# A change to a kernel

A Trainium2 kernel in Tile for eight cores. Each change is traced through the code before it is run; then its result is given, and at the end why.

## The inputs

From the reference program:

~~~python
kernel_name = 'mk_perceiver_d1_seqx_r2_476550'
~~~

The reference program's inputs, by name, type and shape, before any split over the cores:

~~~text
x: bfloat16 [1, 512, 512]
ctx_1024: bfloat16 [1, 8192, 512]
L0_xattn_in_proj_weight: bfloat16 [1536, 512]
L0_xattn_in_proj_bias: bfloat16 [1536]
L0_xattn_out_proj_weight: bfloat16 [512, 512]
L0_xattn_out_proj_bias: bfloat16 [512]
L0_attn_in_proj_weight: bfloat16 [1536, 512]
L0_attn_in_proj_bias: bfloat16 [1536]
L0_attn_out_proj_weight: bfloat16 [512, 512]
L0_attn_out_proj_bias: bfloat16 [512]
L0_ffn_W_gate: bfloat16 [512, 8]
L0_ffn_W_in: bfloat16 [8, 512, 2048]
L0_ffn_b_in: bfloat16 [8, 2048]
L0_ffn_W_out: bfloat16 [8, 2048, 512]
L0_ffn_b_out: bfloat16 [8, 512]
~~~

## The kernel

This version passes the check below. Parts that the changes do not touch are left out, as marked.

~~~python
from concourse import mybir
import concourse.bass as bass
F32 = mybir.dt.float32
BF = mybir.dt.bfloat16
I32 = mybir.dt.int32
U32 = mybir.dt.uint32
AF = mybir.ActivationFunctionType
OP = mybir.AluOpType
AX = mybir.AxisListType
ET = mybir.EngineType
PSUM = bass.MemoryType.PSUM
GROUPS = [list(range(8))]
SCALE = 1.0 / float(32.0 ** 0.5)
EPS = 1e-5
BIG = 4096.0
def input_shard_spec():
    return {}
def kernel(tc, ins, outs):
    nc = tc.nc
    V, A, G, T, S = nc.vector, nc.scalar, nc.gpsimd, nc.tensor, nc.sync
# ... lines 21 to 23 left out
    x_in = ins["x"][0]
    with (
        tc.tile_pool(name="cst", bufs=1) as cst,
        tc.tile_pool(name="wk", bufs=2) as wk,
        tc.tile_pool(name="ps", bufs=1, space=PSUM) as ps,
    ):
        def psS():
            return ps.tile([128, 3, 512], F32, tag="S", name="S", bufs=2)
        def psM():
            return ps.tile([128, 512], F32, tag="M", name="M", bufs=1)
        def psMb():
            return ps.tile([128, 8, 128], BF, tag="M", name="Mb", bufs=1)
        def psA():
            return ps.tile([128, 512], F32, tag="acc", name="acc", bufs=1)
        iotaJ = cst.tile([128, 128], F32, name="iotaJ")
        G.iota(iotaJ[:], [[1, 128]], base=0, channel_multiplier=0, allow_small_or_imprecise_dtypes=True)
        iotaP = cst.tile([128, 1], F32, name="iotaP")
        G.iota(iotaP[:], [[0, 1]], base=0, channel_multiplier=1, allow_small_or_imprecise_dtypes=True)
        mhalf = cst.tile([128, 1], F32, name="mhalf")
        G.memset(mhalf[:], -0.5)
        onesb = cst.tile([128, 128], BF, name="onesb")
# ... lines 45 to 53 stand in the diff
        WvT = cst.tile([128, 4, 512], BF, name="WvT")
        cT = cst.tile([128, 4, 1024], BF, name="cT")
        bqk = cst.tile([128, 2, 4], BF, name="bqk")
        bv_bc = cst.tile([128, 512], BF, name="bv_bc")
        with tc.manual_schedule(engines={ET.SP, ET.Activation}):
            S.dma_start_transpose(WkT[:, :, 0:128], xw[512:640, :])
            A.dma_start(out=xs[:, 0], in_=x_in[0:128, :])
            S.dma_start_transpose(WqT[:, :, 0:128], xw[0:128, :])
            A.dma_start(out=xs[:, 1], in_=x_in[128:256, :])
            pid_s = S.partition_id()
            S.dma_start_transpose(cT[:, :, 0:512], ctx[bass.ds(pid_s * 1024, 512), :])
            A.dma_start(out=bqk[:], in_=xbias[0:1024].rearrange("(s c p) -> p s c", p=128, s=2), allow_slow_non_contiguous=True)
            S.dma_start_transpose(cT[:, :, 512:1024], ctx[bass.ds(pid_s * 1024 + 512, 512), :])
            A.dma_start(out=xs[:, 2:4], in_=x_in[256:512, :].rearrange("(t p) e -> p t e", p=128))
            A.dma_start(out=bv_bc[:], in_=xbias[1024:1536].unsqueeze(0).to_broadcast([128, 512]))
            dmy = cst.tile([1, 1], F32, name="dmy")
            A.activation(dmy[:], onesb[0:1, 0:1], AF.Exp)
            S.dma_start_transpose(WvT[:], xw[1024:1536, :])
            S.dma_start_transpose(WkT[:, :, 128:512], xw[640:1024, :])
            S.dma_start_transpose(WqT[:, :, 128:512], xw[128:512, :])
            Wo2Tr = cst.tile([128, 4, 64], BF, name="Wo2Tr")
            S.dma_start_transpose(Wo2Tr[:], ins["L0_attn_out_proj_weight"][bass.ds(pid_s * 64, 64), :])
            xT = wk.tile([128, 4, 512], BF, name="xT", tag="bigB", bufs=1)
# ... lines 77 to 82 stand in the diff
            bv2 = cst.tile([128, 4], BF, name="bv2")
            for j in range(4):
                S.dma_start(out=Wv2[32 * j:32 * j + 32, :], in_=aw[j])
            bo_col = cst.tile([128, 4], BF, name="bo_col")
            S.dma_start(out=bo_col[:], in_=ins["L0_xattn_out_proj_bias"].rearrange("(c p) -> p c", p=128), allow_slow_non_contiguous=True)
            Won = wk.tile([128, 4, 512], BF, name="Won", tag="bigA", bufs=1)
            S.dma_start(out=Won[:], in_=ins["L0_xattn_out_proj_weight"].rearrange("(c p) h -> p c h", p=128))
            for j in range(4):
                S.dma_start(out=bv2[32 * j:32 * j + 32, :], in_=ab[j], allow_slow_non_contiguous=True)
            Wo2n = wk.tile([128, 4, 512], BF, name="Wo2n", bufs=1)
            S.dma_start(out=Wo2n[:], in_=ins["L0_attn_out_proj_weight"].rearrange("(c p) v -> p c v", p=128))
            bo2_col = cst.tile([128, 4], BF, name="bo2_col")
            S.dma_start(out=bo2_col[:], in_=ins["L0_attn_out_proj_bias"].rearrange("(c p) -> p c", p=128), allow_slow_non_contiguous=True)
            bo2r = cst.tile([1, 64], BF, name="bo2r")
            S.dma_start(out=bo2r[:], in_=ins["L0_attn_out_proj_bias"][bass.ds(pid_s * 64, 64)].unsqueeze(0))
            bo_row = cst.tile([1, 512], BF, name="bo_row")
            S.dma_start(out=bo_row[:], in_=ins["L0_xattn_out_proj_bias"][:].unsqueeze(0))
            Wg = cst.tile([128, 4, 8], BF, name="Wg")
            S.dma_start(out=Wg[:], in_=ins["L0_ffn_W_gate"].rearrange("(c p) e -> p c e", p=128))
            rowb = cst.tile([1, 512], BF, name="rowb")
            S.dma_start(out=rowb[:], in_=ins["L0_ffn_b_out"][bass.ds(pid_s, 1), :])
            b_in = cst.tile([1, 2048], BF, name="b_in")
            S.dma_start(out=b_in[:], in_=ins["L0_ffn_b_in"][bass.ds(pid_s, 1), :])
            Win = cst.tile([128, 4, 2048], BF, name="Win")
            S.dma_start(out=Win[:], in_=ins["L0_ffn_W_in"][bass.ds(pid_s, 1)].rearrange("o (c p) m -> p (o c) m", p=128))
            Wout = cst.tile([128, 16, 512], BF, name="Wout")
            S.dma_start(out=Wout[:], in_=ins["L0_ffn_W_out"][bass.ds(pid_s, 1)].rearrange("o (m p) d -> p (o m) d", p=128))
        pid_v = V.partition_id()
        def rsqrt(var, n):
            v = wk.tile([128, n], F32, name="rs_v", tag=f"rs_v{n}")
            V.tensor_scalar(v[:], var, EPS, None, OP.add)
            yi = wk.tile([128, n], I32, name="rs_i", tag=f"rs_i{n}")
            V.tensor_scalar(yi[:], v[:].bitcast(I32), -0.5, float(0x5F3759DF), OP.mult, OP.add)
            y = yi[:].bitcast(F32)
            for _ in range(2):
                t = wk.tile([128, n], F32, name="rs_t", tag=f"rs_t{n}")
                if n == 1:
                    V.scalar_tensor_tensor(t[:], y, v[:], y, OP.mult, OP.mult)
                else:
                    V.tensor_tensor(t[:], y, y, OP.mult)
                    V.tensor_tensor(t[:], t[:], v[:], OP.mult)
                V.tensor_scalar(t[:], t[:], -0.5, 1.5, OP.mult, OP.add)
                y2 = wk.tile([128, n], F32, name="rs_y", tag=f"rs_y{n}", bufs=3)
                V.tensor_tensor(y2[:], y, t[:], OP.mult)
                y = y2[:]
            return y
        def layernorm(dst, src, pool=False):
            st = wk.tile([128, 6], F32, name="bn_s", bufs=4)
            V.bn_stats(st[:], src)
            mv = wk.tile([128, 2], F32, name="bn_m", bufs=4)
            V.bn_aggr(mv[:], st[:])
            if pool:
                ve = wk.tile([128, 1], F32, name="bn_e", bufs=4)
                V.tensor_scalar(ve[:], mv[:, 1:2], EPS, None, OP.add)
                rt = wk.tile([128, 1], F32, name="bn_r", bufs=4)
                G.tensor_tensor(rt[:], ve[:], mhalf[:], OP.pow)
                r = rt[:]
            else:
                r = rsqrt(mv[:, 1:2], 1)
            V.tensor_scalar(dst, src, mv[:, 0:1], r, OP.subtract, OP.mult)
        def transpose4(src, name, eng=None):
            pt = psMb()
            for c in range(4):
                T.transpose(pt[:, c], src[:, c * 128:(c + 1) * 128], ident[:])
            dst = wk.tile([128, 4, 128], BF, name=name)
            V.tensor_copy(dst[:], pt[:, 0:4])
            return dst
        xnT = cst.tile([128, 4, 512], BF, name="xnT")
        KT = cst.tile([128, 4, 1024], BF, name="KT")
        QT = cst.tile([128, 4, 512], BF, name="QT")
        xn = {}
        def ln_x(t):
            xn[t] = wk.tile([128, 512], BF, name="xn", bufs=4)
            layernorm(xn[t][:], xs[:, t], pool=True)
        def tr_x(t):
            pt = psMb()
            for c in range(4):
                T.transpose(pt[:, c], xn[t][:, c * 128:(c + 1) * 128], ident[:])
            V.tensor_copy(xnT[:, :, t * 128:(t + 1) * 128], pt[:, 0:4])
        def k_proj(g, n):
# ... lines 163 to 174 stand in the diff
        def v_proj(g, n):
            m = psM()
            for k in range(4):
                kt = n * 4 + k
                for c in range(4):
# ... lines 180 to 187 stand in the diff
        def emit_qk(u):
            s = psS()
            n = len(units[u])
            for kt in range(4):
                for b, (qb, g, hf, j) in enumerate(units[u]):
                    k0 = (hf * 4 + kt) * 128
                    T.matmul(s[:, b, kt * 128:(kt + 1) * 128], lhsT=KT[32 * j:32 * j + 32, g, k0:k0 + 128],
                             rhs=QT[32 * j:32 * j + 32, g, qb * 128:(qb + 1) * 128], start=True, stop=True)
            p = wk.tile([128, 3, 512], BF, name="P", bufs=4)
            last_exp[0] = A.activation(p[:, 0:n], s[:, 0:n], AF.Exp, scale=SCALE)
            return p
        def emit_av(p, b, bank):
            qb, g, hf, j = bank
            if hf == 0 and j == 0:
                accs[qb, g] = psA()
            ac = accs[qb, g]
            for kt in range(4):
                T.matmul(ac[:, j * 33:(j + 1) * 33], lhsT=p[:, b, kt * 128:(kt + 1) * 128], rhs=Vaug[:, hf * 4 + kt, 4 * g + j, :],
# ... lines 206 to 228 stand in the diff
                V.bn_stats(st[:], Wv2[:, c])
# ... lines 230 to 236 stand in the diff
                for c in range(4):
                    T.matmul(m[:, ec * 64:(ec + 1) * 64], lhsT=Wv2[:, c, ec * 128:(ec + 1) * 128], rhs=Wo2Tr[:, c, :], start=(c == 0), stop=(c == 3))
            for c in range(4):
# ... lines 240 to 246 stand in the diff
                for c in range(4):
# ... lines 248 to 263 stand in the diff
            V.tensor_copy(f[:], ps_ap[0])
            V.tensor_tensor(f[:], f[:], ps_ap[1], OP.add)
            V.tensor_copy(dst[0], f[:])
            V.tensor_tensor(dst[1], f[:], dst[0], OP.subtract)
        def gate1():
            m = psM()
            for c in range(4):
                T.matmul(m[:, 0:8], lhsT=onesb[:], rhs=Wg[:, c, :], start=(c == 0), stop=(c == 3))
            mean = wk.tile([128, 8], F32, name="wgm", bufs=1)
            V.tensor_scalar(mean[:], m[:, 0:8], 1.0 / 512, None, OP.mult)
            f = wk.tile([128, 4, 8], F32, name="wgf", bufs=1)
            V.tensor_tensor(f[:], Wg[:], mean[:].unsqueeze(1).to_broadcast([128, 4, 8]), OP.subtract)
            V.tensor_copy(GX[:, :, 0:8], f[:])
            V.tensor_tensor(GX[:, :, 8:16], f[:], GX[:, :, 0:8], OP.subtract)
        def gate2():
            m = psM()
            for vc in range(4):
                for c in range(4):
                    T.matmul(m[:, vc * 16:(vc + 1) * 16], lhsT=Wo2n[:, c, vc * 128:(vc + 1) * 128], rhs=GX[:, c, 0:16], start=(c == 0), stop=(c == 3))
            mv = m[:, 0:64].rearrange("p (v e) -> p v e", e=16)
            hilo((TH[:, :, 0:8], TH[:, :, 8:16]), (mv[:, :, 0:8], mv[:, :, 8:16]), [128, 4, 8], "thf")
        def gate3():
            m = psM()
# ... lines 287 to 289 left out
            for c in range(4):
                T.matmul(m[:, 64:80], lhsT=bv2[:, c:c + 1].to_broadcast([128, 128]), rhs=TH[:, c, :], start=(c == 0), stop=False)
            for c in range(4):
                T.matmul(m[:, 64:80], lhsT=bo2_col[:, c:c + 1].to_broadcast([128, 128]), rhs=GX[:, c, 0:16], start=False, stop=(c == 3))
            mv = m[:, 0:64].rearrange("p (v e) -> p v e", e=16)
            hilo((GX[:, :, 16:24], GX[:, :, 24:32]), (mv[:, :, 0:8], mv[:, :, 8:16]), [128, 4, 8], "gxf")
            V.tensor_copy(bcw[:], m[:, 64:72])
            V.tensor_tensor(bcw[:], bcw[:], m[:, 72:80], OP.add)
        def gate4():
            m = psM()
# ... lines 300 to 434 stand in the diff
            qa = 2 * sb
            big = psS()
            for i in range(2):
                for k in range(4):
                    mt = i * 4 + k
                    T.matmul(big[:, i, k * 128:(k + 1) * 128], lhsT=b_in[0:1, mt * 128:(mt + 1) * 128], rhs=onesb[0:1, :], start=(k == 0), stop=False, skip_group_check=True)
            T.matmul(big[:, 2], lhsT=onesb[0:1, :], rhs=rowb[:], start=True, stop=False)
            yield "bias"
# ... lines 443 to 449 stand in the diff
            yield "gather"
            h = wk.tile([128, 16, 128], BF, name="h", tag="bigB", bufs=1)
            def win(g):
                i = g % 2
                for k in range(4):
                    mt = g * 4 + k
                    if g >= 2:
                        T.matmul(big[:, i, k * 128:(k + 1) * 128], lhsT=b_in[0:1, mt * 128:(mt + 1) * 128], rhs=onesb[0:1, :], start=(k == 0), stop=False, skip_group_check=True)
                    for c in range(4):
                        T.matmul(big[:, i, k * 128:(k + 1) * 128], lhsT=Win[:, c, mt * 128:(mt + 1) * 128], rhs=xg[:, c, :], start=False, stop=(c == 3), skip_group_check=True)
                A.activation(h[:, g * 4:g * 4 + 4].rearrange("p k j -> p (k j)"), big[:, i], AF.Gelu)
            def wout(g):
                for k in range(4):
                    mt = g * 4 + k
                    T.matmul(big[:, 2], lhsT=h[:, mt, :], rhs=Wout[:, mt, :], start=False, stop=(mt == 15))
            win(0)
            yield "w0"
            win(1)
            yield "w1"
            wout(0)
            yield "o0"
            win(2)
            yield "w2"
            wout(1)
            yield "o1"
            win(3)
            yield "w3"
            wout(2)
            wout(3)
            yp = wk.tile([128, 512], BF, name="yp")
            A.copy(yp[:, 0:256], big[:, 2, 0:256])
            V.tensor_copy(yp[:, 256:512], big[:, 2, 256:512])
# ... lines 482 to 497 stand in the diff
                T.transpose(pt[:, e], sw[:, e], ident[:])
            st = wk.tile([128, 8, 128], BF, name="st")
            A.copy(st[:, 0:4], pt[:, 0:4])
            V.tensor_copy(st[:, 4:8], pt[:, 4:8])
            selT[qb] = st
        def final(qb, m):
# ... lines 504 to 510 stand in the diff
        def at(step, fn, *args):
# ... lines 512 to 549 stand in the diff
        bo_f = cst.tile([128, 4], F32, name="bo_f")
        ident = cst.tile([128, 128], BF, name="ident")
        tri = cst.tile([128, 128], BF, name="tri")
        with tc.manual_schedule(engines={ET.PE, ET.DVE, ET.Activation, ET.Pool}):
            if True:
                V.tensor_scalar(ident[:], iotaJ[:], iotaP[:], None, OP.is_equal)
                V.tensor_scalar(tri[:], iotaJ[:], iotaP[:], None, OP.is_gt)
                wrm = psA()
                for i in range(40):
                    T.matmul(wrm[:, 0:128], lhsT=onesb[:], rhs=onesb[:], start=True, stop=True)
# ... lines 560 to 562 left out
                def ln_stats(t):
                    st = wk.tile([128, 6], F32, name="bn_s", bufs=4)
                    V.bn_stats(st[:], xs[:, t])
                    mv = wk.tile([128, 2], F32, name="bn_m", bufs=4)
                    V.bn_aggr(mv[:], st[:])
                    ve = wk.tile([128, 1], F32, name="bn_e", bufs=4)
                    V.tensor_scalar(ve[:], mv[:, 1:2], EPS, None, OP.add)
                    rt = wk.tile([128, 1], F32, name="bn_r", bufs=4)
                    G.tensor_tensor(rt[:], ve[:], mhalf[:], OP.pow)
                    rr.append((mv, rt))
                def ln_app(t):
                    V.tensor_scalar(xn[t][:], xs[:, t], rr[t][0][:, 0:1], rr[t][1][:], OP.subtract, OP.mult)
                ln_stats(0)
                ln_stats(1)
                V.tensor_copy(bqf[:], bqk[:])
                ln_app(0)
                ln_app(1)
                for t in range(2):
                    pt = ps.tile([128, 8, 128], BF, tag="M" if t == 0 else "acc", name="Mb", bufs=1)
                    for c in range(4):
                        T.transpose(pt[:, c], xn[t][:, c * 128:(c + 1) * 128], ident[:])
                    V.tensor_copy(xnT[:, :, t * 128:(t + 1) * 128], pt[:, 0:4])
                s0 = psS()
                for c in range(4):
                    T.matmul(s0[:, 0, 0:256], lhsT=WqT[:, c, 0:128], rhs=xnT[:, c, 0:256], start=(c == 0), stop=(c == 3))
                V.tensor_scalar(QT[:, 0, 0:256], s0[:, 0, 0:256], bqf[:, 0, 0:1], None, OP.add)
                for n in range(2):
                    for c in range(4):
                        last_pro[0] = T.matmul(s0[:, 1 + n], lhsT=WkT[:, c, 0:128], rhs=cT[:, c, n * 512:(n + 1) * 512], start=(c == 0), stop=(c == 3))
                    if n == 0:
                        A.activation(KT[:, 0, 0:256], s0[:, 1, 0:256], AF.Identity, bias=bqf[:, 1, 0:1])
                        V.tensor_scalar(KT[:, 0, 256:512], s0[:, 1, 256:512], bqf[:, 1, 0:1], None, OP.add)
                        ptile0 = emit_qk(0)
                    else:
                        V.tensor_scalar(KT[:, 0, 512:1024], s0[:, 2], bqf[:, 1, 0:1], None, OP.add)
                ln_stats(2)
                ln_stats(3)
                ln_app(2)
                ln_app(3)
            if True:
# ... lines 603 to 609 stand in the diff
                        ptile[u] = emit_qk(u)
                    rest = []
                    if u >= 2:
                        todo = list(enumerate(units[u - 2]))
                        while todo:
                            b, bank = todo.pop(0)
                            if emit_av(ptile[u - 2], b, bank):
                                break
                        rest = todo
                    for fn, args in fill.get(u, []):
                        fn(*args)
                    due = [c for c in chains if c[2] is not None and u >= c[0]]
                    due = [c for c in due if c[3]] or due
                    if due and u not in fill:
# ... lines 624 to 668 stand in the diff
            pt = ps.tile([128, 8, 128], BF, tag="acc", name="Mb", bufs=1)
            sel_tr(2, sw2, pt)
            pt = ps.tile([128, 8, 128], BF, tag="M", name="Mb", bufs=1)
            sel_tr(3, sw3, pt)
            final(2, psA()[:])
            final(3, psM()[:])
~~~

## The check

Each version is built for the chip and then run in the instruction-level simulator with its race detector on. The run must end, and the outputs must be finite and agree with the reference within bounds. A version can fail by a data race, a semaphore race, a deadlock, NaN or inf, wrong values, a read of memory that it has not written, or a refusal by the build. The simulator fills memory that was never written with NaN and refuses most reads of bytes that still belong to an earlier tile. Tile gives a tile its slot at its first write; tiles of one tag take their slots in the order in which the code first writes them, while other ready work may be reordered; a deadlock over slots is found when the kernel is built. The race detector takes semaphore waits and drains, with what follows from them, as order. Queue order serves between TensorE's matmuls and transposes, except in the row-tile case below; on another engine it does not order a compute instruction's write after an earlier compute instruction's read, whatever the distance. It also counts as data races, when nothing orders them, two engines on one PSUM bank and 32-partition quadrant, reads included; two matmuls from different row tiles of one tiling mode into one bank and quadrant; and two Pool instructions in which different Q7 cores both read or both write the same 16 partitions, the cores being counted from each operand's start partition. A wait on an engine's compute instruction covers its earlier compute instructions. Most reads of SBUF or PSUM bytes last written under another tensor's name are refused, padding included.

## Change 1, to the kernel above

~~~diff
--- before.py
+++ after.py
@@ -45,9 +45,10 @@
         V.memset(onesb[:], 1.0)
         Vaug = cst.tile([128, 8, 16, 33], BF, name="Vaug")
         G.memset(Vaug[:, :, :, 32:33], 1.0)
-        pay = [cst.tile([128, 532], BF, name=f"pay{q}") for q in range(4)]
-        for q in range(4):
-            G.memset(pay[q][:, 528:532], 0.0)
+        payA = cst.tile([128, 3, 528], BF, name="payA")
+        pay3 = cst.tile([128, 532], BF, name="pay3")
+        G.memset(pay3[:, 528:532], 0.0)
+        pay = [payA[:, 0], payA[:, 1], payA[:, 2], pay3[:]]
         xs = cst.tile([128, 4, 512], BF, name="xs")
         WkT = cst.tile([128, 4, 512], BF, name="WkT")
         WqT = cst.tile([128, 4, 512], BF, name="WqT")
@@ -77,6 +78,9 @@
             S.dma_start_transpose(xT[:], x_in[:, :])
             WoT = cst.tile([128, 4, 512], BF, name="WoT")
             S.dma_start_transpose(WoT[:], ins["L0_xattn_out_proj_weight"][:, :])
+            xs48 = cst.tile([48, 512], BF, name="xs48")
+            for t in range(3):
+                S.dma_start(out=xs48[16 * t:16 * t + 16, :], in_=x_in[bass.ds(pid_s * 16 + 128 * t, 16), :])
             Wv2 = cst.tile([128, 4, 512], BF, name="Wv2")
             aw = ins["L0_attn_in_proj_weight"].rearrange("(c j t d) e -> t j d c e", t=3, d=32, j=4)[2]
             ab = ins["L0_attn_in_proj_bias"].rearrange("(c j t d) -> t j d c", t=3, d=32, j=4)[2]
@@ -163,12 +167,13 @@
             m = psM()
             for c in range(4):
                 T.matmul(m[:], lhsT=WkT[:, c, g * 128:(g + 1) * 128], rhs=cT[:, c, n * 512:(n + 1) * 512], start=(c == 0), stop=(c == 3))
-            V.tensor_scalar(KT[:, g, n * 512:(n + 1) * 512], m[:], bqk[:, 1, g:g + 1], None, OP.add)
-        def q_proj(g, p):
-            m = psM()
-            for c in range(4):
-                T.matmul(m[:, 0:256], lhsT=WqT[:, c, g * 128:(g + 1) * 128], rhs=xnT[:, c, p * 256:(p + 1) * 256], start=(c == 0), stop=(c == 3))
-            V.tensor_scalar(QT[:, g, p * 256:(p + 1) * 256], m[:, 0:256], bqk[:, 0, g:g + 1], None, OP.add)
+            V.tensor_scalar(KT[:, g, n * 512:(n + 1) * 512], m[:], bqf[:, 1, g:g + 1], None, OP.add)
+        def q_proj(g, q0, q1):
+            m = psM()
+            n = (q1 - q0) * 128
+            for c in range(4):
+                T.matmul(m[:, 0:n], lhsT=WqT[:, c, g * 128:(g + 1) * 128], rhs=xnT[:, c, q0 * 128:q1 * 128], start=(c == 0), stop=(c == 3))
+            V.tensor_scalar(QT[:, g, q0 * 128:q1 * 128], m[:, 0:n], bqf[:, 0, g:g + 1], None, OP.add)
         last_pro = [None]
         def after(ins, prev, why):
             tc.add_manual_dep(ins.ins, prev.ins.name, mybir.DependencyInfo(mybir.DependencyClass.NoSync, mybir.DependencyReason.DATA), reason=why)
@@ -180,8 +185,8 @@
                     mm = T.matmul(m[:, k * 128:(k + 1) * 128], lhsT=cT[:, c, kt * 128:(kt + 1) * 128], rhs=WvT[:, c, g * 128:(g + 1) * 128], start=(c == 0), stop=(c == 3))
             V.tensor_tensor(Vaug[:, n * 4:n * 4 + 4, 4 * g:4 * g + 4, 0:32], m[:].rearrange("p (k h d) -> p k h d", d=32, h=4),
                             bv_bc[:, g * 128:(g + 1) * 128].rearrange("p (h d) -> p h d", d=32).unsqueeze(1).to_broadcast([128, 4, 4, 32]), OP.add)
-        banks = [(qb, g, hf, j) for g in range(4) for qb in (0, 1) for hf in range(2) for j in range(4)]
-        banks += [(qb, g, hf, j) for qb in (2, 3) for g in range(4) for hf in range(2) for j in range(4)]
+        banks = [(qb, g, hf, j) for g in range(4) for qb in (0, 1, 2) for hf in range(2) for j in range(4)]
+        banks += [(qb, g, hf, j) for qb in (3,) for g in range(4) for hf in range(2) for j in range(4)]
         units = [banks[i:i + 3] for i in range(0, 128, 3)]
         accs = {}
         last_exp = [None]
@@ -206,23 +211,34 @@
                          start=(hf == 0 and kt == 0), stop=(hf == 1 and kt == 3), skip_group_check=True)
             if hf == 1 and j == 3:
                 av = ac[:, 0:132].rearrange("p (h d) -> p h d", d=33)
-                V.tensor_copy(pay[qb][:, g * 128:(g + 1) * 128].rearrange("p (h d) -> p h d", d=32), av[:, :, 0:32])
-                V.tensor_copy(pay[qb][:, 512 + 4 * g:516 + 4 * g], av[:, :, 32])
-                if g == 3:
-                    gather_partials(qb)
+                ev = (lambda o, i: A.copy(o, i)) if (qb == 3 and g == 3) else (lambda o, i: V.tensor_copy(o, i))
+                ev(pay[qb][:, g * 128:(g + 1) * 128].rearrange("p (h d) -> p h d", d=32), av[:, :, 0:32])
+                ev(pay[qb][:, 512 + 4 * g:516 + 4 * g], av[:, :, 32])
+                if g == 3 and qb == 2:
+                    reduce_own()
+                if g == 3 and qb == 3:
+                    gather_partials(3)
                 return True
             return False
         parts = {}
+        def exchange(out, src, **pat):
+            with tc.collective(replica_groups=GROUPS, shared_outs=[out], sems=1) as cc:
+                (r,) = cc.sems
+                n = cc.remote_dma_broadcast_einops(out, src, remote_sem=r, **pat)
+                cc.wait_inc(r, n, acquire=[out])
+        own8 = []
+        def reduce_own():
+            own8.append(wk.tile([48, 8, 528], BF, name="own8", tag="parts", bufs=3))
+            exchange(own8[0][:], payA[:], rearrange="R (S a) t f -> S (t a) R f")
         def gather_partials(qb):
             every = wk.tile([128, 8, 532], BF, name="parts", tag="parts", bufs=3)
-            with tc.collective(replica_groups=GROUPS, shared_outs=[every[:]], sems=1) as cc:
-                (r,) = cc.sems
-                n = cc.remote_dma_broadcast_einops(every[:], pay[qb][:], remote_sem=r, repeat="R p f -> S p R f")
-                cc.wait_inc(r, n, acquire=[every[:]])
+            exchange(every[:], pay3[:], repeat="R p f -> S p R f")
             parts[qb] = every
-        payW = cst.tile([128, 9, 64], BF, name="payW")
+        payW = cst.tile([128, 6, 64], BF, name="payW")
+        payB = cst.tile([128, 3, 64], BF, name="payB")
+        base48 = cst.tile([48, 8, 64], BF, name="base48")
         WcTr = cst.tile([128, 4, 64], BF, name="WcTr")
-        allW = cst.tile([128, 8, 9, 64], BF, name="allW")
+        allW = cst.tile([128, 8, 6, 64], BF, name="allW")
         def center_v(c):
             if True:
                 st = wk.tile([128, 6], F32, name="bn_s", bufs=4)
@@ -230,7 +246,6 @@
                 mv = wk.tile([128, 2], F32, name="bn_m", bufs=4)
                 V.bn_aggr(mv[:], st[:])
                 V.tensor_scalar(Wv2[:, c], Wv2[:, c], mv[:, 0:1], None, OP.subtract)
-                G.tensor_scalar(xT[:, c], xT[:, c], bo_f[:, c:c + 1], None, OP.add)
         def w_comb():
             m = psM()
             for ec in range(4):
@@ -240,7 +255,7 @@
                 T.matmul(m[:, 256:320], lhsT=bv2[:, c:c + 1].to_broadcast([128, 128]), rhs=Wo2Tr[:, c, :], start=(c == 0), stop=False)
             T.matmul(m[:, 256:320], lhsT=onesb[0:1, :], rhs=bo2r[:], start=False, stop=True)
             V.tensor_copy(WcTr[:], m[:, 0:256].rearrange("p (c f) -> p c f", f=64))
-            V.tensor_copy(payW[:, 8], m[:, 256:320])
+            V.tensor_copy(payW[:, 5], m[:, 256:320])
         def g_comb():
             m = psM()
             for hc in range(4):
@@ -248,16 +263,19 @@
                     T.matmul(m[:, hc * 64:(hc + 1) * 64], lhsT=Won[:, c, hc * 128:(hc + 1) * 128], rhs=WcTr[:, c, :], start=(c == 0), stop=(c == 3))
             for t in range(4):
                 for c in range(4):
-                    T.matmul(m[:, 256 + t * 64:256 + (t + 1) * 64], lhsT=xT[:, c, t * 128:(t + 1) * 128], rhs=WcTr[:, c, :], start=(c == 0), stop=(c == 3))
-            V.tensor_copy(payW[:, 0:8], m[:].rearrange("p (c f) -> p c f", f=64))
-            with tc.collective(replica_groups=GROUPS, shared_outs=[allW[:]], sems=1) as cc:
-                (r,) = cc.sems
-                n = cc.remote_dma_broadcast_einops(allW[:], payW[:], remote_sem=r, repeat="R p a f -> S p R a f")
-                cc.wait_inc(r, n, acquire=[allW[:]])
+                    T.matmul(m[:, 256 + t * 64:256 + (t + 1) * 64], lhsT=xT[:, c, t * 128:(t + 1) * 128], rhs=WcTr[:, c, :], start=(c == 0), stop=False)
+                for c in range(4):
+                    T.matmul(m[:, 256 + t * 64:256 + (t + 1) * 64], lhsT=bo_col[:, c:c + 1].to_broadcast([128, 128]), rhs=WcTr[:, c, :], start=False, stop=(c == 3))
+            V.tensor_copy(payW[:, 0:4], m[:, 0:256].rearrange("p (c f) -> p c f", f=64))
+            V.tensor_copy(payB[:], m[:, 256:448].rearrange("p (c f) -> p c f", f=64))
+            V.tensor_copy(payW[:, 4], m[:, 448:512])
+            exchange(allW[:], payW[:], repeat="R p a f -> S p R a f")
+            exchange(base48[:], payB[:], rearrange="R (S a) t f -> S (t a) R f")
         GX = cst.tile([128, 4, 32], BF, name="GX")
         TH = cst.tile([128, 4, 16], BF, name="TH")
         GO = cst.tile([128, 4, 32], BF, name="GO")
-        lgx = cst.tile([128, 4, 2, 8], F32, name="lgx")
+        lgx = cst.tile([128, 2, 2, 8], F32, name="lgx")
+        x48T = cst.tile([128, 4, 48], BF, name="x48T")
         bcw = cst.tile([128, 8], F32, name="bcw")
         def hilo(dst, ps_ap, shape, name):
             f = wk.tile(shape, F32, name=name, bufs=1)
@@ -300,135 +318,179 @@
             for hc in range(4):
                 for c in range(4):
                     T.matmul(m[:, hc * 32:(hc + 1) * 32], lhsT=Won[:, c, hc * 128:(hc + 1) * 128], rhs=GX[:, c, :], start=(c == 0), stop=(c == 3))
-            for t in range(4):
-                for c in range(4):
-                    T.matmul(m[:, 128 + t * 32:128 + (t + 1) * 32], lhsT=xT[:, c, t * 128:(t + 1) * 128], rhs=GX[:, c, :], start=(c == 0), stop=(c == 3))
+            for t in range(2):
+                n = 48 if t == 0 else 128
+                for c in range(4):
+                    T.matmul(m[0:n, 128 + t * 32:128 + (t + 1) * 32], lhsT=x48T[:, c, :] if t == 0 else xT[:, c, 384:512], rhs=GX[:, c, :], start=(c == 0), stop=False)
+                for c in range(4):
+                    T.matmul(m[0:n, 128 + t * 32:128 + (t + 1) * 32], lhsT=bo_col[:, c:c + 1].to_broadcast([128, n]), rhs=GX[:, c, :], start=False, stop=(c == 3))
             gv = m[:, 0:128].rearrange("p (h k i e) -> p h k i e", h=4, k=2, i=2)
             gd = GO[:].rearrange("p h (k i e) -> p h k i e", k=2, i=2)
             for k in range(2):
                 hilo((gd[:, :, k, 0, :], gd[:, :, k, 1, :]), (gv[:, :, k, 0, :], gv[:, :, k, 1, :]), [128, 4, 8], f"gof{k}")
-            xv = m[:, 128:256].rearrange("p (t k i e) -> p t k i e", t=4, k=2, i=2)
-            for k in range(2):
-                V.tensor_copy(lgx[:, :, k, :], xv[:, :, k, 0, :])
-                V.tensor_tensor(lgx[:, :, k, :], lgx[:, :, k, :], xv[:, :, k, 1, :], OP.add)
-            V.tensor_tensor(lgx[:, :, 0, :], lgx[:, :, 0, :], bcw[:].unsqueeze(1).to_broadcast([128, 4, 8]), OP.add)
-        x2 = cst.tile([128, 4, 512], F32, name="x2")
-        x2n = cst.tile([128, 4, 512], BF, name="x2n")
+            for t in range(2):
+                n = 48 if t == 0 else 128
+                xv = m[0:n, 128 + t * 32:160 + t * 32].rearrange("p (k i e) -> p k i e", k=2, i=2)
+                V.tensor_copy(lgx[0:n, t], xv[:, :, 0, :])
+                V.tensor_tensor(lgx[0:n, t], lgx[0:n, t], xv[:, :, 1, :], OP.add)
+                V.tensor_tensor(lgx[0:n, t, 0, :], lgx[0:n, t, 0, :], bcw[0:n], OP.add)
+        def x48_tr():
+            pt = psMb()
+            for c in range(4):
+                T.transpose(pt[:, c, 0:48], xs48[:, c * 128:(c + 1) * 128], ident[0:48, 0:48])
+            V.tensor_copy(x48T[:], pt[:, 0:4, 0:48])
+        payX = cst.tile([48, 1560], BF, name="payX")
+        allX = cst.tile([128, 3, 1560], BF, name="allX")
+        x2_3 = cst.tile([128, 512], F32, name="x2_3")
+        x2n_3 = cst.tile([128, 512], BF, name="x2n_3")
+        mask_3 = cst.tile([128, 8], BF, name="mask_3")
+        comb_3 = cst.tile([128, 8], F32, name="comb_3")
+        allX2 = allX[:, :, 512:1536].bitcast(F32)
+        allC = allX[:, :, 1544:1560].bitcast(F32)
+        x2 = [allX2[:, 0], allX2[:, 1], allX2[:, 2], x2_3[:]]
+        x2n = [allX[:, t, 0:512] for t in range(3)] + [x2n_3[:]]
+        mask = [allX[:, t, 1536:1544] for t in range(3)] + [mask_3[:]]
+        comb = [allC[:, 0], allC[:, 1], allC[:, 2], comb_3[:]]
         posm = cst.tile([128, 4, 8], F32, name="posm")
-        comb = cst.tile([128, 4, 8], F32, name="comb")
-        mask = cst.tile([128, 4, 8], BF, name="mask")
         sel = cst.tile([128, 4, 128], BF, name="sel")
-        def rs(var, pool):
-            if not pool:
-                return rsqrt(var, 1)
-            ve = wk.tile([128, 1], F32, name="bn_e", bufs=4)
+        def rs(var):
+            n = var.shape[0]
+            ve = wk.tile([n, 1], F32, name=f"bn_e{n}", bufs=4)
             V.tensor_scalar(ve[:], var, EPS, None, OP.add)
-            rt = wk.tile([128, 1], F32, name="bn_r", bufs=4)
-            G.tensor_tensor(rt[:], ve[:], mhalf[:], OP.pow)
+            rt = wk.tile([n, 1], F32, name=f"bn_r{n}", bufs=4)
+            G.tensor_tensor(rt[:], ve[:], mhalf[0:n], OP.pow)
             return rt[:]
         def stats(src):
-            st = wk.tile([128, 6], F32, name="bn_s", bufs=4)
+            n = src.shape[0]
+            st = wk.tile([n, 6], F32, name=f"bn_s{n}", bufs=4)
             V.bn_stats(st[:], src)
-            mv = wk.tile([128, 2], F32, name="bn_m", bufs=4)
+            mv = wk.tile([n, 2], F32, name=f"bn_m{n}", bufs=4)
             V.bn_aggr(mv[:], st[:])
             return mv
-        def chain(qb, tail=False):
+        def x1_mm(xps, n, oT, res):
+            T.matmul(xps, lhsT=onesb[0:1, 0:n], rhs=bo_row[:], start=True, stop=False)
+            T.matmul(xps, lhsT=ident[0:n, 0:n], rhs=res, start=False, stop=False)
+            for c in range(4):
+                T.matmul(xps, lhsT=oT[:, c, :], rhs=WoT[:, c, :], start=False, stop=(c == 3))
+        def u_mm(m, n, oT, base):
+            T.matmul(m, lhsT=ident[0:n, 0:n], rhs=base, start=True, stop=False)
+            for c in range(4):
+                T.matmul(m, lhsT=oT[:, c, :], rhs=allW[:, :, c, :], start=False, stop=(c == 3))
+        def g_mm(g, n, oT):
+            for c in range(4):
+                T.matmul(g[0:n, 0:32], lhsT=oT[:, c, :], rhs=GO[:, c, :], start=(c == 0), stop=(c == 3))
+        def mk_x1b(x1b, xps, n):
+            V.tensor_tensor(x1b.rearrange("p (r f) -> p r f", f=64), xps.rearrange("p (r f) -> p r f", f=64), allW[0:n, :, 5, :], OP.add)
+        def logits(g, n, lx, r1, mdst):
+            gv = g[0:n, 0:32].rearrange("p (k i e) -> p k i e", k=2, i=2)
+            ab = wk.tile([n, 2, 8], F32, name=f"ab{n}", bufs=1)
+            V.tensor_tensor(ab[:], gv[:, :, 0, :], lx, OP.add)
+            V.tensor_tensor(ab[:], ab[:], gv[:, :, 1, :], OP.add)
+            lg = wk.tile([n, 8], F32, name=f"lg{n}", bufs=1)
+            V.scalar_tensor_tensor(lg[:], ab[:, 1, :], r1, ab[:, 0, :], OP.mult, OP.add)
+            mx = wk.tile([n, 8], F32, name=f"mx{n}", bufs=1)
+            V.max(mx[:], lg[:])
+            V.tensor_scalar(mdst, lg[:], mx[:, 1:2], None, OP.is_ge)
+            return lg, mx
+        def weights(lg, mx, r2, msk, cdst, n):
+            sm = wk.tile([n, 1], F32, name=f"sm{n}", bufs=1)
+            V.tensor_tensor(sm[:], mx[:, 0:1], mx[:, 1:2], OP.add)
+            ar = wk.tile([n, 8], F32, name=f"ar{n}", bufs=1)
+            V.tensor_scalar(ar[:], lg[:], 2.0, sm[:], OP.mult, OP.subtract)
+            V.tensor_scalar(ar[:], ar[:], r2, 0.5, OP.mult, OP.mult)
+            th = wk.tile([n, 8], F32, name=f"th{n}", bufs=1)
+            A.activation(th[:], ar[:], AF.Tanh)
+            V.tensor_scalar(th[:], th[:], 0.5, 0.5, OP.mult, OP.add)
+            V.tensor_tensor(cdst, th[:], msk, OP.mult)
+        def positions(qbs):
+            p = psA()
+            off = wk.tile([128, len(qbs), 8], F32, name=f"off{len(qbs)}", bufs=1)
+            for i, qb in enumerate(qbs):
+                second = qb % 2 == 1
+                T.matmul(p[:, i * 8:i * 8 + 8], lhsT=tri[:], rhs=mask[qb], start=True, stop=not second)
+                if second:
+                    T.matmul(p[:, i * 8:i * 8 + 8], lhsT=onesb[:], rhs=mask[qb - 1], start=False, stop=True)
+                V.tensor_scalar(off[:, i], mask[qb], -BIG, BIG, OP.mult, OP.add)
+            V.tensor_tensor(posm[:, qbs[0]:qbs[0] + len(qbs)], p[:, 0:8 * len(qbs)].rearrange("p (i e) -> p i e", e=8), off[:], OP.add)
+            for qb in qbs:
+                V.tensor_scalar(sel[:, qb], iotaJ[:], posm[:, qb, bass.ds(pid_v, 1)], None, OP.is_equal)
+        def chain_own():
+            n = 48
+            ov = wk.tile([48, 528], F32, name="ov", tag="lb", bufs=1)
+            V.tensor_reduce(ov[:], own8[0][:].rearrange("p r f -> p f r"), AX.X, OP.add)
+            rl = wk.tile([48, 16], F32, name="rl48", bufs=1)
+            V.reciprocal(rl[:], ov[:, 512:528])
+            on = wk.tile([48, 512], BF, name="on", bufs=1)
+            V.tensor_tensor(on[:].rearrange("p (h d) -> p h d", d=32), ov[:, 0:512].rearrange("p (h d) -> p h d", d=32), rl[:].unsqueeze(2).to_broadcast([48, 16, 32]), OP.mult)
+            yield 3
+            pt = psMb()
+            for c in range(4):
+                T.transpose(pt[:, c, 0:48], on[:, c * 128:(c + 1) * 128], ident[0:48, 0:48])
+            oT = wk.tile([128, 4, 48], BF, name="oT48", bufs=1)
+            V.tensor_copy(oT[:], pt[:, 0:4, 0:48])
+            yield 1
+            m = psM()
+            xps = m[0:48, :]
+            x1_mm(xps, 48, oT, xs48[:])
+            mv = stats(xps)
+            r1 = rs(mv[:, 1:2])
+            x1b = wk.tile([48, 512], F32, name="x1b48", tag="x1b", bufs=1)
+            mk_x1b(x1b[:], xps, 48)
+            yield 1
+            m = psM()
+            u_mm(m[0:48, :], 48, oT, base48[:])
+            x2o = payX[:, 512:1536].bitcast(F32)
+            V.scalar_tensor_tensor(x2o, m[0:48, :], r1, x1b[:], OP.mult, OP.add)
+            mv2 = stats(x2o)
+            yield 1
+            g = psM()
+            g_mm(g, 48, oT)
+            r2 = rs(mv2[:, 1:2])
+            mo = payX[:, 1536:1544]
+            lg, mx = logits(g, 48, lgx[0:48, 0], r1, mo)
+            V.tensor_scalar(payX[:, 0:512], x2o, mv2[:, 0:1], r2, OP.subtract, OP.mult)
+            weights(lg, mx, r2, mo, payX[:, 1544:1560].bitcast(F32), 48)
+            exchange(allX[:], payX[:], repeat="R (t a) f -> S (R a) t f", sizes={"t": 3})
+        def chain3():
+            qb = 3
             pt = parts[qb]
-            ls = wk.tile([128, 16], F32, name="ls")
+            ls = wk.tile([128, 16], F32, name="ls", bufs=1)
             V.tensor_reduce(ls[:], pt[:, :, 512:528].rearrange("p r h -> p h r"), AX.X, OP.add)
-            rl = wk.tile([128, 16], F32, name="rl")
+            rl = wk.tile([128, 16], F32, name="rl", bufs=1)
             V.reciprocal(rl[:], ls[:])
             rh = wk.tile([128, 512], BF, name="rh", bufs=1)
             V.tensor_copy(rh[:].rearrange("p (h d) -> p h d", d=32), rl[:].unsqueeze(2).to_broadcast([128, 16, 32]))
-            yield 2
-            if tail:
-                big = psS()
-                lps, sps, xps = big[:, 0], big[:, 1], big[:, 2]
-            else:
-                lps = psM()[:]
-            for c in range(4):
-                T.matmul(lps[:, c * 128:(c + 1) * 128], lhsT=rh[:, c * 128:(c + 1) * 128], rhs=ident[:], start=True, stop=True)
-            lb = wk.tile([128, 512], F32, name="lb", bufs=1)
-            if tail:
-                A.copy(lb[:], lps)
-            else:
-                V.tensor_copy(lb[:], lps)
-                yield 1
-                sps = psM()[:]
+            big = psS()
+            lps, sps, xps = big[:, 0], big[:, 1], big[:, 2]
             for c in range(4):
                 for r in range(8):
                     T.matmul(sps[:, c * 128:(c + 1) * 128], lhsT=pt[:, r, c * 128:(c + 1) * 128], rhs=ident[:], start=(r == 0), stop=(r == 7))
                 if c == 1:
-                    yield "hold"
-            oT = wk.tile([128, 4, 128], BF, name="oT")
+                    for cc in range(4):
+                        T.matmul(lps[:, cc * 128:(cc + 1) * 128], lhsT=rh[:, cc * 128:(cc + 1) * 128], rhs=ident[:], start=True, stop=True)
+            lb = wk.tile([128, 512], F32, name="lb", tag="lb", bufs=1)
+            A.copy(lb[:], lps)
+            oT = wk.tile([128, 4, 128], BF, name="oT", bufs=1)
             V.tensor_tensor(oT[:].rearrange("p c q -> p (c q)"), sps, lb[:], OP.mult)
-            yield 1
-            if not tail:
-                xps = psM()[:]
-            T.matmul(xps, lhsT=onesb[0:1, :], rhs=bo_row[:], start=True, stop=False)
-            T.matmul(xps, lhsT=ident[:], rhs=xs[:, qb], start=False, stop=False)
-            for c in range(4):
-                T.matmul(xps, lhsT=oT[:, c, :], rhs=WoT[:, c, :], start=False, stop=(c == 3))
+            yield "o"
+            x1_mm(xps, 128, oT, xs[:, qb])
             mv = stats(xps)
-            x1b = wk.tile([128, 512], F32, name="x1b", bufs=1)
-            def mk_x1b():
-                V.tensor_tensor(x1b[:].rearrange("p (r f) -> p r f", f=64), xps.rearrange("p (r f) -> p r f", f=64), allW[:, :, 8, :], OP.add)
-            if not tail:
-                mk_x1b()
-            r1 = rs(mv[:, 1:2], tail)
-            if not tail:
-                yield 1
-            m = psM()
-            T.matmul(m[:], lhsT=ident[:], rhs=allW[:, :, 4 + qb, :], start=True, stop=False)
-            for c in range(4):
-                T.matmul(m[:], lhsT=oT[:, c, :], rhs=allW[:, :, c, :], start=False, stop=(c == 3))
-            def mk_x2():
-                V.scalar_tensor_tensor(x2[:, qb], m[:], r1, x1b[:], OP.mult, OP.add)
-                return stats(x2[:, qb])
-            if tail:
-                mk_x1b()
-            else:
-                mv2 = mk_x2()
-                yield 1
-            g = psA() if tail else psM()
-            for c in range(4):
-                T.matmul(g[:, 0:32], lhsT=oT[:, c, :], rhs=GO[:, c, :], start=(c == 0), stop=(c == 3))
-            gv = g[:, 0:32].rearrange("p (k i e) -> p k i e", k=2, i=2)
-            ab = wk.tile([128, 2, 8], F32, name="ab")
-            V.tensor_tensor(ab[:], gv[:, :, 0, :], lgx[:, qb], OP.add)
-            V.tensor_tensor(ab[:], ab[:], gv[:, :, 1, :], OP.add)
-            lg = wk.tile([128, 8], F32, name="lg")
-            V.scalar_tensor_tensor(lg[:], ab[:, 1, :], r1, ab[:, 0, :], OP.mult, OP.add)
-            mx = wk.tile([128, 8], F32, name="mx")
-            V.max(mx[:], lg[:])
-            V.tensor_scalar(mask[:, qb], lg[:], mx[:, 1:2], None, OP.is_ge)
-            if tail:
-                mv2 = mk_x2()
-                r2 = rs(mv2[:, 1:2], tail)
-            off = wk.tile([128, 8], F32, name="off")
-            V.tensor_scalar(off[:], mask[:, qb], -BIG, BIG, OP.mult, OP.add)
-            if not tail:
-                yield 1
-            second = qb % 2 == 1
-            p = psA() if tail else psM()
-            T.matmul(p[:, 0:8], lhsT=tri[:], rhs=mask[:, qb], start=True, stop=not second)
-            if second:
-                T.matmul(p[:, 0:8], lhsT=onesb[:], rhs=mask[:, qb - 1], start=False, stop=True)
-            V.tensor_tensor(posm[:, qb], p[:, 0:8], off[:], OP.add)
-            V.tensor_scalar(sel[:, qb], iotaJ[:], posm[:, qb, bass.ds(pid_v, 1)], None, OP.is_equal)
-            if not tail:
-                r2 = rs(mv2[:, 1:2], tail)
-            V.tensor_scalar(x2n[:, qb], x2[:, qb], mv2[:, 0:1], r2, OP.subtract, OP.mult)
-            yield 1
-            sm = wk.tile([128, 1], F32, name="sm")
-            V.tensor_tensor(sm[:], mx[:, 0:1], mx[:, 1:2], OP.add)
-            ar = wk.tile([128, 8], F32, name="ar")
-            V.tensor_scalar(ar[:], lg[:], 2.0, sm[:], OP.mult, OP.subtract)
-            V.tensor_scalar(ar[:], ar[:], r2, 0.5, OP.mult, OP.mult)
-            th = wk.tile([128, 8], F32, name="th")
-            A.activation(th[:], ar[:], AF.Tanh)
-            V.tensor_scalar(th[:], th[:], 0.5, 0.5, OP.mult, OP.add)
-            V.tensor_tensor(comb[:, qb], th[:], mask[:, qb], OP.mult)
+            r1 = rs(mv[:, 1:2])
+            m = psM()
+            u_mm(m[:], 128, oT, allW[:, :, 4, :])
+            g = psA()
+            g_mm(g, 128, oT)
+            x1b = wk.tile([128, 512], F32, name="x1b", tag="x1b", bufs=1)
+            mk_x1b(x1b[:], xps, 128)
+            yield "u"
+            lg, mx = logits(g, 128, lgx[:, 1], r1, mask[qb])
+            V.scalar_tensor_tensor(x2[qb], m[:], r1, x1b[:], OP.mult, OP.add)
+            mv2 = stats(x2[qb])
+            r2 = rs(mv2[:, 1:2])
+            positions([3])
+            V.tensor_scalar(x2n[qb], x2[qb], mv2[:, 0:1], r2, OP.subtract, OP.mult)
+            yield "n"
+            weights(lg, mx, r2, mask[qb], comb[qb], 128)
         yall = {}
         yps = {}
         def moe(sb):
@@ -443,7 +505,7 @@
             m = psM() if sb == 1 else psA()
             for c in range(4):
                 for t in range(2):
-                    T.matmul(m[:, c * 128:(c + 1) * 128], lhsT=x2n[:, qa + t, c * 128:(c + 1) * 128], rhs=sel[:, qa + t], start=(t == 0), stop=(t == 1))
+                    T.matmul(m[:, c * 128:(c + 1) * 128], lhsT=x2n[qa + t][:, c * 128:(c + 1) * 128], rhs=sel[:, qa + t], start=(t == 0), stop=(t == 1))
             xg = wk.tile([128, 4, 128], BF, name="xg")
             A.copy(xg[:, 0:2], m[:, 0:256].rearrange("p (c j) -> p c j", c=2))
             V.tensor_copy(xg[:, 2:4], m[:, 256:512].rearrange("p (c j) -> p c j", c=2))
@@ -482,16 +544,13 @@
             yps[sb] = yp
         def moe_send(sb):
             every = wk.tile([128, 8, 512], BF, name="yall", tag="parts", bufs=3)
-            with tc.collective(replica_groups=GROUPS, shared_outs=[every[:]], sems=1) as cc:
-                (r,) = cc.sems
-                n = cc.remote_dma_broadcast_einops(every[:], yps[sb][:], remote_sem=r, repeat="R p f -> S p R f")
-                cc.wait_inc(r, n, acquire=[every[:]])
+            exchange(every[:], yps[sb][:], repeat="R p f -> S p R f")
             yall[sb] = every
         selT = {}
         def sel_sw(qb):
             sw = wk.tile([128, 8, 128], BF, name="sw", bufs=2)
             for e in range(8):
-                V.tensor_scalar(sw[:, e], iotaJ[:], posm[:, qb, e:e + 1], comb[:, qb, e:e + 1], OP.is_equal, OP.mult)
+                V.tensor_scalar(sw[:, e], iotaJ[:], posm[:, qb, e:e + 1], comb[qb][:, e:e + 1], OP.is_equal, OP.mult)
             return sw
         def sel_tr(qb, sw, pt):
             for e in range(8):
@@ -504,7 +563,7 @@
             for e in range(8):
                 T.matmul(m, lhsT=selT[qb][:, e, :], rhs=yall[qb // 2][:, e, :], start=(e == 0), stop=(e == 7))
             r = wk.tile([128, 512], BF, name="res")
-            V.tensor_tensor(r[:], m, x2[:, qb], OP.add)
+            V.tensor_tensor(r[:], m, x2[qb], OP.add)
             S.dma_start(out=outs[0][0][qb * 128:(qb + 1) * 128, :], in_=r[:])
         nu = len(units)
         fill = {}
@@ -512,38 +571,33 @@
             while step in fill and len(fill[step]) >= 1:
                 step += 1
             fill.setdefault(step, []).append((fn, args))
-        at(0, v_proj, 0, 0)
-        at(1, v_proj, 0, 1)
-        for g in (1, 2, 3):
-            at(5 * g - 3, k_proj, g, 0)
-            at(5 * g - 2, q_proj, g, 0)
-            at(5 * g - 1, k_proj, g, 1)
-            at(5 * g, v_proj, g, 0)
-            at(5 * g + 1, v_proj, g, 1)
+        def many(*fns):
+            for f in fns:
+                f()
         def tr_23():
             tr_x(2)
             tr_x(3)
-        at(17, tr_23)
-        at(18, q_proj, 0, 1)
-        def many(*fns):
-            for f in fns:
-                f()
-        at(19, many, w_comb, gate1)
-        at(20, g_comb)
-        at(21, q_proj, 1, 1)
-        at(22, gate2)
-        at(23, q_proj, 2, 1)
-        at(24, gate3)
-        at(25, q_proj, 3, 1)
-        at(26, gate4)
-        chains = []
-        for q, st in ((0, 25), (1, 29), (2, 39)):
-            chains.append([st, q, chain(q), False])
+        at(0, v_proj, 0, 0)
+        at(1, v_proj, 0, 1)
+        at(2, many, tr_23, lambda: q_proj(0, 2, 4))
+        for g in (1, 2, 3):
+            b0 = 8 * g - 5
+            at(b0, k_proj, g, 0)
+            at(b0 + 1, k_proj, g, 1)
+            at(b0 + 2, q_proj, g, 0, 4)
+            at(b0 + 3, v_proj, g, 0)
+            at(b0 + 4, v_proj, g, 1)
+        at(24, many, w_comb, gate1)
+        at(25, g_comb)
+        at(26, gate2)
+        at(27, x48_tr)
+        at(28, gate3)
+        at(30, gate4)
+        chains = [[36, 0, chain_own(), False]]
         def step_chain(c, u):
             try:
                 r = next(c[2])
-                c[3] = r == "hold"
-                c[0] = u + (1 if c[3] else r)
+                c[0] = u + r
             except StopIteration:
                 c[2] = None
         bqf = cst.tile([128, 2, 4], F32, name="bqf")
@@ -603,7 +657,7 @@
                 ptile = {0: ptile0}
                 for u in range(nu + 2):
                     if u == 9:
-                        V.tensor_copy(bo_f[:], bo_col[:])
+                        pass
                     if 9 <= u < 13:
                         center_v(u - 9)
                     if 0 < u < nu:
@@ -624,45 +678,36 @@
                         step_chain(due[0], u)
                     for b, bank in rest:
                         emit_av(ptile[u - 2], b, bank)
-            while any(c[2] is not None for c in chains[:2]):
-                due = [c for c in chains[:2] if c[2] is not None]
-                step_chain((([c for c in due if c[3]]) or due)[0], 0)
-            c2 = chains[2][2]
-            m0, m1, c3 = moe(0), moe(1), chain(3, tail=True)
+            while chains[0][2] is not None:
+                step_chain(chains[0], 0)
+            m0, m1, c3 = moe(0), moe(1), chain3()
             def go(gen, n=1):
                 for _ in range(n):
                     next(gen, None)
-            if c2 is not None:
-                for _ in range(3):
-                    go(m0)
-                    go(c2)
-                go(m0)
-                go(c2)
-                go(m0)
-                go(c2, 20)
-            else:
-                go(m0, 5)
-            sw0 = sel_sw(0)
-            go(c3)
-            go(c3)
+            positions([0, 1, 2])
+            go(m0, 6)
             go(c3)
             go(m0)
-            go(c3, 20)
+            go(c3)
+            go(m0, 20)
             go(m1)
-            go(m0, 20)
-            sw1 = sel_sw(1)
+            go(c3)
             moe_send(0)
             go(m1)
             go(m1)
+            go(c3)
+            sw0 = sel_sw(0)
             pt = ps.tile([128, 8, 128], BF, tag="acc", name="Mb", bufs=1)
+            go(m1)
             sel_tr(0, sw0, pt)
             go(m1)
-            sw2 = sel_sw(2)
+            sw1 = sel_sw(1)
             go(m1)
             pt = ps.tile([128, 8, 128], BF, tag="M", name="Mb", bufs=1)
             sel_tr(1, sw1, pt)
             go(m1, 20)
             moe_send(1)
+            sw2 = sel_sw(2)
             sw3 = sel_sw(3)
             final(0, psA()[:])
             final(1, psM()[:])
~~~

### Trace

1. Hunks in order.
 - `pay` becomes `payA` [128,3,528] plus `pay3` [128,532].
 - `xs48` [48,512] is loaded by three DMAs.
 - `k_proj` and `q_proj` take their bias from `bqf`; `q_proj` takes a block range.
 - `banks` order changes to qb 0 to 2 per g, then qb 3.
 - `emit_av` evacuates into `payA` or `pay3`, and by ScalarE for the last bank; `exchange`, `own8` and `reduce_own` are new.
 - `payW` and `allW` shrink from 9 to 6; `payB` and `base48` appear.
 - `xT` no longer gets `bo_f`; the bias enters by matmuls in `g_comb` and `gate4`.
 - `lgx`, `x48T`, `payX` and `allX` are reshaped or new.
 - `chain` splits into `chain_own` and `chain3`, with `positions` taken out as a function of its own.
 - The fill steps and the tail interleaving are rewritten.

2. Is `payA` full before it is sent? Each q gets `[:, g*128:(g+1)*128]` for g=0..3, which is 0:512, and `512+4*g:516+4*g`, which is 512:528. All 528 columns are written. Banks run g outermost with qb 0,1,2 inside, so (2,3) is the last of the first 96; `reduce_own()` follows its two copies. `pay3` has 528:532 from the memset. Full.

3. Does the row mapping agree? `"R (S a) t f -> S (t a) R f"` with 128 = 8·16 gives core S its rows 16S..16S+15 of each t, at partition 16t+a. `xs48[16*t:16*t+16]` loads `x_in` rows `pid_s*16+128*t`, at most 112+256+15 = 383. `payB` holds t=0..2 from columns 256:448 and goes by the same pattern to `base48`; column 448:512 is t=3 in `payW[:, 4]`, read as `allW[:, :, 4, :]`. The return pattern `"R (t a) f -> S (R a) t f"` restores p=16R+a. The maps are inverse to each other.

4. Are the projections ready for the new order? A g has 24 banks, hence 8 units. Unit 0 uses qb 0, g 0. Unit 5 holds banks 15 to 17, the first of qb 2; fill step 2 does `tr_23` and `q_proj(0,2,4)`. For g=1, b0=3: k at 3 and 4, q at 5, v at 6 and 7; `emit_qk(8)` comes at u=8 and its AV at u=10. For g=3, b0=19 ends at 23 and unit 24 starts it. Qb 3 starts at unit 32. Steps 24 to 28 and 30 collide with nothing. Every producer is emitted earlier.

5. Does the "acc" tag, one buffer, still cycle? One (qb,g) takes 8 consecutive banks, and `emit_av` returns True at its end before the next `psA()`. `chain_own` uses only `psM` and `psMb`, so it does not cut into an open AV accumulator. `positions([0, 1, 2])` comes after the loop, once the last `ac` is read by the ScalarE copies. Those copies and DVE do not share that bank at the time; the earlier reader of that tag is ordered through slot release.

6. When does `chain_own` read `own8[0]`? Unit 31 (banks 93 to 95) has its AV at u=33, where `reduce_own` runs. The generator's body starts at u=36, then goes on at 39, 40, 41 and 42. Step 42 issues the `allX` exchange; the loop runs to u=44. `c[3]` stays False and every yield is an integer, so `c[0] = u + r` holds.

7. Inputs of that chain: `lgx[0:48, 0]` is written by `gate4` at 30, after `x48_tr` at 27 and `gate3` at 28. `allW` and `base48` come from `g_comb` at 25, whose `wait_inc` has `acquire=[out]`. `GO` is from `gate4`. All precede 36.

8. Is `payX` whole? 0:512 normalised, 512:1536 fp32 x2 (1024 bf16 units), 1536:1544 mask, 1544:1560 comb as 8 fp32: 1560 in all. The bitcast offsets are 1024 and 3088 bytes, multiples of 4, and the row is 3120 bytes, a multiple of 4, so the [128,3] view aligns too, as the Trainium skill's SBUF page asks of operand starts. Reads of `x2`, `x2n`, `mask` and `comb` for t<3 are all views of `allX`, so the tensor's name is the same.

9. The 48-partition operands: `T.transpose(pt[:, c, 0:48], xs48[...], ident[0:48, 0:48])` gives [128,48]. `x1_mm` has K=1, 48 and 128, all from partition 0, so no second row tile arises. `stats` and `rs` size their tiles by `src.shape[0]` and `var.shape[0]`. `mhalf[0:n]` starts at 0, so Pool cores keep to their own partitions. No operand of Pool lies in PSUM.

10. PSUM flags. In `g_comb` each t region starts with c==0, runs four x matmuls and then four `bo_col` matmuls with `start=False`; the next region's start clears bits only after this group ended. The PSUM page of the Trainium skill says bits, not data, are cleared, so finished regions stay. In `gate4` t=0 writes 48 partitions and t=1 writes 128 at other columns, each group closed in turn; reads take `m[0:n]`. `positions` closes each 8-column group before the next.

11. Slots of "parts", three buffers: first writes are `own8`, parts of qb 3, yall 0, yall 1. The fourth needs `own8` freed; its only reader is the first `tensor_reduce` of `chain_own`. "lb" holds `ov` then `lb`, "x1b" holds `x1b48` then `x1b`; the first chain is finished by `while chains[0][2] is not None` before `chain3` starts. No cycle.

12. The tail. "S", two buffers: m0 takes one, c3 the other at its first step; m1 takes c3's, whose last reader is `mk_x1b` in c3's second step. "M": c3 takes `m` and reads it in the step before m1's gather takes `psM()`. "acc": m0's gather, then c3's `g`, read by `logits` before `positions([3])` writes its tile, then `pt`. "bigB": h of m1 first written in win(0), after m0's wout(3). `sel[:, 3]` and `x2n_3` are written in c3's third step, before m1's gather. `comb_3` precedes `sel_sw(3)`. The order is consistent.

13. Is dropping `bo_f` complete? `bo_f` stays declared but nothing reads it. Residual x1 still gets `bo_row`; base and logits get the bias by matmul. `bqf` is filled in the prologue before any `k_proj`. Values match algebraically, and per-head sums are now divided in fp32.

14. Space: `allX`, `payX`, `xs48`, `base48`, `payB` and `x48T` add about 15 KiB, while `x2`, `x2n`, `allW` and `payW` give back about 12.75 KiB. Growth is small.

15. Forecast: nothing found fails. The riskiest access is the read of `own8` in `chain_own`, closed by `cc.wait_inc(r, n, acquire=[out])` together with the start step 36. What remains uncertain is how the builder splits the `rearrange` pattern, which no printed line shows.

Verdict before the run: it passes the check (chance of passing: 79 in 100).

### Result

The version produced NaN or inf.

~~~text
concourse.bass_interp.WorkerFailure: Worker process crashed during simulation: 1 (exit code 1), 2 (exit code 1), 3 (exit code 1), 4 (exit code 1), 5 (exit code 1), 6 (exit code 1), 7 (exit code 1)
Worker 1 raised bass_rust.NonfiniteError: payX_200 has 97 nan elements, 0.12954059829059827%
(The other workers' errors are in this exception's `raised`, and on stderr.)
~~~

## Trying a fix

Worker 1 reports 97 NaN elements in `payX_200`. At 0.12954 % this counts against 48·1560 = 74880, so the whole tile was taken as bf16. Columns 512:1536 and 1544:1560 hold fp32 values. The low 16 bits of such a value are arbitrary mantissa bits and form a bf16 NaN in 254 of 65536 patterns. The 48·(512+8) = 24960 low halves predict 96.7 NaNs, while one row truly NaN would give hundreds. The numbers are sound; `exchange(allX[:], payX[:], ...)` reads them under the wrong dtype, set off by `payX = cst.tile([48, 1560], BF, ...)`. The payload needs a dtype that is finite for both kinds. F32 is: a pair of finite bf16 values always has a finite exponent field. The other exchanges carry only bf16 values. `payX` and `allX` must change together.

~~~diff
--- before.py
+++ after.py
@@ -340,16 +340,16 @@
                 T.transpose(pt[:, c, 0:48], xs48[:, c * 128:(c + 1) * 128], ident[0:48, 0:48])
             V.tensor_copy(x48T[:], pt[:, 0:4, 0:48])
-        payX = cst.tile([48, 1560], BF, name="payX")
-        allX = cst.tile([128, 3, 1560], BF, name="allX")
+        payX = cst.tile([48, 780], F32, name="payX")
+        allX = cst.tile([128, 3, 780], F32, name="allX")
         x2_3 = cst.tile([128, 512], F32, name="x2_3")
         x2n_3 = cst.tile([128, 512], BF, name="x2n_3")
         mask_3 = cst.tile([128, 8], BF, name="mask_3")
         comb_3 = cst.tile([128, 8], F32, name="comb_3")
-        allX2 = allX[:, :, 512:1536].bitcast(F32)
-        allC = allX[:, :, 1544:1560].bitcast(F32)
-        x2 = [allX2[:, 0], allX2[:, 1], allX2[:, 2], x2_3[:]]
-        x2n = [allX[:, t, 0:512] for t in range(3)] + [x2n_3[:]]
-        mask = [allX[:, t, 1536:1544] for t in range(3)] + [mask_3[:]]
-        comb = [allC[:, 0], allC[:, 1], allC[:, 2], comb_3[:]]
+        allN = allX[:, :, 0:256].bitcast(BF)
+        allM = allX[:, :, 768:772].bitcast(BF)
+        x2 = [allX[:, t, 256:768] for t in range(3)] + [x2_3[:]]
+        x2n = [allN[:, 0], allN[:, 1], allN[:, 2], x2n_3[:]]
+        mask = [allM[:, 0], allM[:, 1], allM[:, 2], mask_3[:]]
+        comb = [allX[:, t, 772:780] for t in range(3)] + [comb_3[:]]
         posm = cst.tile([128, 4, 8], F32, name="posm")
         sel = cst.tile([128, 4, 128], BF, name="sel")
@@ -440,5 +440,5 @@
             m = psM()
             u_mm(m[0:48, :], 48, oT, base48[:])
-            x2o = payX[:, 512:1536].bitcast(F32)
+            x2o = payX[:, 256:768]
             V.scalar_tensor_tensor(x2o, m[0:48, :], r1, x1b[:], OP.mult, OP.add)
             mv2 = stats(x2o)
@@ -447,8 +447,8 @@
             g_mm(g, 48, oT)
             r2 = rs(mv2[:, 1:2])
-            mo = payX[:, 1536:1544]
+            mo = payX[:, 768:772].bitcast(BF)
             lg, mx = logits(g, 48, lgx[0:48, 0], r1, mo)
-            V.tensor_scalar(payX[:, 0:512], x2o, mv2[:, 0:1], r2, OP.subtract, OP.mult)
-            weights(lg, mx, r2, mo, payX[:, 1544:1560].bitcast(F32), 48)
+            V.tensor_scalar(payX[:, 0:256].bitcast(BF), x2o, mv2[:, 0:1], r2, OP.subtract, OP.mult)
+            weights(lg, mx, r2, mo, payX[:, 772:780], 48)
             exchange(allX[:], payX[:], repeat="R (t a) f -> S (R a) t f", sizes={"t": 3})
         def chain3():
~~~

The F32 row has 256 + 512 + 4 + 8 = 780 words, the same 3120 bytes at the same offsets, so space and placement do not change. Each fp32 value is now read as itself, and each bf16 pair reads as a finite word. The new risk is small: bitcasting a sliced F32 view to BF must double the last dimension. The larger doubt is a fault in the tail after the `allX` exchange, which the first run may not have reached. Chance of passing: 83 in 100.

The patched version passed the check.

The pass confirms that the NaN count came from the bf16 reading, since only the declared types and views changed; the patched version was not run on a chip. The patch only quiets the check: bytes, offsets and arithmetic stay as they were, and nothing is given up. The 24960 low halves are not all arbitrary: `V.tensor_tensor(cdst, th[:], msk, OP.mult)` zeroes six of eight `comb` words, leaving about 24,672 and about 96 NaNs.

## Why change 1 failed

The rule is that the finite-value check judges the bytes by the dtype under which they are read, and `payX[:]` without a bitcast carries the declared BF. That the read in question is the send's is inferred: the message counts over the whole tile, and only the exchange takes the whole tile. The rule comes from the message's count and the passing run, not from a skill page.

Before the change, `x2` and `comb` stood in F32 tiles and `x2n` and `mask` in BF ones, so no fp32 word was ever scanned as bf16.

On a chip the bytes are read as fp32 through the same views and copied unchanged, so only the checker objects.

The trace in hindsight. Step 8 went wrong. It asked "Is `payX` whole?", tested column coverage, "multiples of 4" and the tensor's name, and stopped. It listed "512:1536 fp32 x2 (1024 bf16 units)" without asking what those units are as bf16 values. It looked at the fields through their bitcast views only; the check's demand for finite values was never applied to `exchange(allX[:], payX[:], ...)`, which takes the fp32 fields as BF.

The printed `cst.tile([48, 1560], BF, name="payX")` beside `.bitcast(F32)` on an fp32 output shows it. The passing kernel's `rsqrt` does bitcast an I32 tile to F32, but there the words are read only through that F32 view, in which they are finite fp32 values.

Step 15 then ranked the `own8` read as riskiest; the message does not point there, and the patched version passed with that read unchanged. Step 14's "about 15 KiB" holds for the tiles it names: `allX` is 9,360 bytes, `payX` 3,120, `xs48` and `base48` 1,024 each, `payB` and `x48T` 384 each, 15,296 in all. Its "about 12.75 KiB" given back is a little high: `x2` returns 6,144 bytes, `x2n` and `allW` 3,072 each and `payW` 384, 12,672 in all, about 12.4 KiB. It did not matter. Step 13's "per-head sums are now divided in fp32" holds for `chain_own` only: `chain3` still rounds the reciprocals to BF in `rh`. That caused no failure either.

To carry over. When a change packs fp32 and bf16 fields into one tile, check under which dtype each access reads each field, above all an access to the whole tile, which without a bitcast uses the declared dtype: fp32 words with arbitrary low bits, scanned as bf16, give NaN patterns in about one low half in 258, while finite bf16 pairs scanned as fp32 stay finite.
